# A change to a kernel

A Trainium2 kernel in raw Bass. Each change is traced through the code before it is run; then its result is given, and at the end why.

## The inputs

From the reference program:

~~~python
kernel_name = 'mk_vit_tower_postln_d2_tok_img256_r4_8ef08d'
~~~

The reference program's inputs, by name, type and shape:

~~~text
x: float32 [64, 1, 84, 84]
L0_tok_W: float32 [7, 64]
L0_tok_b: float32 [64]
L0_attn_Q: float32 [64, 64]
L0_attn_K: float32 [64, 64]
L0_attn_V: float32 [64, 64]
L0_ffn_Wr: float32 [64, 8]
L0_ffn_br: float32 [8]
L0_ffn_W1: float32 [8, 64, 64]
L0_ffn_b1: float32 [8, 64]
L0_ffn_g1: float32 [8, 64]
L0_ffn_be1: float32 [8, 64]
L0_ffn_m1: float32 [8, 64]
L0_ffn_v1: float32 [8, 64]
L0_ffn_W2: float32 [8, 64, 64]
L0_ffn_b2: float32 [8, 64]
L0_ffn_g2: float32 [8, 64]
L0_ffn_be2: float32 [8, 64]
L0_ffn_m2: float32 [8, 64]
L0_ffn_v2: float32 [8, 64]
L0_ffn_Wo: float32 [8, 64, 64]
L0_ffn_bo: float32 [8, 64]
L1_attn_E: float32 [64, 256]
L1_attn_Dx: float32 [256, 64]
L1_attn_Dy: float32 [256, 64]
L1_ffn_W_gat: float32 [64, 16]
L1_ffn_att_src: float32 [4, 4]
L1_ffn_att_dst: float32 [4, 4]
L1_ffn_b_gat: float32 [16]
L1_ffn_ln_gamma: float32 [16]
L1_ffn_ln_beta: float32 [16]
L1_ffn_W1: float32 [4, 64, 128]
L1_ffn_b1: float32 [4, 128]
L1_ffn_W2: float32 [4, 128, 64]
L1_ffn_b2: float32 [4, 64]
L1_ffn_edge_index: int32 [2, 262144]
~~~

## The kernel

This version passes the check below. Parts that the changes do not touch are left out, as marked.

~~~python
from contextlib import ExitStack
import numpy as np
import concourse.bass as bass
from concourse import mybir
ALU = mybir.AluOpType
ACT = mybir.ActivationFunctionType
F32 = mybir.dt.float32
BF16 = mybir.dt.bfloat16
I32 = mybir.dt.int32
AX_X = mybir.AxisListType.X
B, IMG = 64, 84
T, D = 64, 64
NTOK = B * T
P = 128
NC = NTOK // P
TILE = 512
NT = NTOK // TILE
CPT = TILE // P
EXP0, NPAIR = 8, 4
NSTATE, NH2 = 256, 2
EXP1, HID1 = 4, 128
HEADS = 4
LN_EPS, BN_EPS, L1_EPS, DECAY = 1e-5, 1e-3, 1e-12, 0.97
# ... lines 24 to 41 left out
PART = 256
ROW = 24
BIG = 1e30
MAP_OPS = [(0, 0), (1, 0), (0, 1), (1, 1), (3, 2), (2, 3), (3, 3)]
def resize_matrix(n):
    inv = n / 8.0
# ... lines 48 to 94 left out
class Steps:
    def __init__(self, eng, sem, base=0):
        self.eng, self.sem, self.base, self.n = eng, sem, base, 0
    def then(self, ins):
        self.mark(ins)
        self.wait()
    def wait(self):
        self.eng.wait_ge(self.sem, self.base + self.n)
    def close(self, per):
        assert self.n < per
        self.wait()
        self.eng.sem_inc(self.sem, per - self.n)
    def mark(self, ins):
        ins.then_inc(self.sem, 1)
        self.n += 1
        return self.n
class Shared:
    def __init__(self):
        self.semaphores = []
def stage(nc, G):
    st = ExitStack()
    st.sb = lambda name, shape, dt=F32: st.enter_context(nc.sbuf_tensor(name, shape, dt))
    st.sem = lambda name: new_semaphore(nc, G, name)
    return st
def new_semaphore(nc, G, name):
    G.semaphores.append(nc.alloc_semaphore(name=name))
# ... lines 121 to 124 left out
    nc.all_engine_barrier()
    G.semaphores = []
# ... lines 127 to 197 stand in the diff
def tokens_and_counts(nc, G, A):
    with stage(nc, G) as st:
        X = st.sb("images", [IMG, B, IMG])
        two = st.sb("col_ops_then_rows_done", [IMG, 8 * NOP * IMG])
        cols = two[0:NMAP, :].rearrange("m (q w) -> m q w", w=IMG)
        Y = two[:, 0:NOP * B * 8].rearrange("w (v b i) -> w v b i", v=NOP, b=B)
        rows = st.sb("row_ops", [IMG, NOP * 8])
        Wm = st.sb("embed_w", [NMAP, D])
        bias = st.sb("embed_b", [D, 1])
# ... lines 207 to 226 left out
        par_in = st.sem("embed_params_in")
# ... lines 228 to 233 left out
        e_in, c_in, own = st.sem("edges_in"), st.sem("hist_consts_in"), st.sem("counts_dve_steps")
# ... lines 235 to 242 left out
        with nc.Block() as block:
            @block.sync
            def _(sp):
                sp.dma_start(e_i[:, 0, :], ev[0]).then_inc(e_in, 16)
                sp.dma_start(e_i[:, 1, :], ev[1]).then_inc(e_in, 16)
                sp.dma_start(rows[:, :], A["c_rows"]).then_inc(par_in, 16)
# ... lines 249 to 337 left out
            def _(dve):
# ... lines 339 to 377 left out
                o.wait()
# ... lines 379 to 381 left out
                o.wait()
# ... lines 383 to 422 left out
def attention0_and_sort(nc, G, A):
    with stage(nc, G) as st:
# ... lines 425 to 430 stand in the diff
        other = st.sb("other_image", [P, P])
        S = st.sb("scores", [P, NC, P])
# ... lines 433 to 437 left out
        R = st.sb("attn_sum", [P, NC, D])
        par_in = st.sem("attn0_params_in")
# ... lines 440 to 443 left out
        t_mm, t_act = st.sem("probs_turned"), st.sem("probs_t_kept")
# ... lines 445 to 451 stand in the diff
        upto = st.sb("upto", [P, P], BF16)
# ... lines 453 to 474 left out
        tri_s, own0, own, hot_s = (st.sem("triangles"), st.sem("sort_dve_setup"), st.sem("sort_dve_steps"),
# ... lines 476 to 481 left out
        cand, both = G.keys[:, 0:CAND], G.keys[:, :]
        scat_last = st.sem("slots_written_0")
        with nc.Block() as block:
# ... lines 485 to 503 left out
            def _(sp):
                sp.dma_start(Qw[:, :], A["L0_attn_Q"]).then_inc(par_in, 16)
                sp.dma_start(Kw[:, :], A["L0_attn_K"]).then_inc(par_in, 16)
                sp.dma_start(IV[:, 0:D], A["c_ident"][0:D, 0:D]).then_inc(par_in, 16)
                sp.dma_start(IV[:, D:2 * D], A["L0_attn_VT"]).then_inc(par_in, 16)
                sp.dma_start(other[:, :], A["c_other"]).then_inc(par_in, 16)
# ... lines 510 to 514 left out
            def _(pe):
                pe.wait_ge(par_in, 80)
                pe.matmul(G.bank[0][0:D, 0:D], Qw[:, :], Kw[:, :], start=True, stop=True).then_inc(g_mm, 1)
                pe.wait_ge(g_kept, 1)
                for k in range(NT):
                    pe.matmul(G.bank[k][0:D, :], GT[:, :], G.hT[:, k * TILE:(k + 1) * TILE],
                              start=True, stop=True).then_inc(z_mm, 1)
                for k in range(NT):
                    pe.wait_ge(z_act, k + 1)
                    for i in range(CPT):
# ... lines 525 to 530 stand in the diff
                        c = k * CPT + i
                        ins = pe.matmul(G.bank[k][:, i * P:(i + 1) * P], G.hT[:, c * P:(c + 1) * P], IV[:, :],
# ... lines 533 to 535 left out
                pe.wait_ge(hv_act, NT)
                count, total = G.bank[6][:, 0:P], G.bank[7][:, 0:P]
# ... lines 538 to 567 left out
                for k in range(NT):
                    pe.wait_ge(s_exp, (k + 1) * CPT)
# ... lines 570 to 574 left out
                for k in range(4):
                    pe.wait_ge(t_act, NT)
# ... lines 577 to 583 left out
            def _(act):
# ... lines 585 to 597 left out
                for k in range(NT):
                    act.wait_ge(t_mm, k + 1)
                    act.copy(ET[:, k * CPT:(k + 1) * CPT, :], G.bank[k % 6][:, :]).then_inc(t_act, 1)
# ... lines 601 to 603 left out
            def _(dve):
# ... lines 605 to 612 left out
                f0.wait()
# ... lines 614 to 616 left out
                def rounds_of(o, b, work):
                    for j in range(ALWAYS):
                        work(j)
                    o.wait()
                    dve.sem_inc(seen_dve, 1)
                    for js in ASKED:
                        at, j = o.n, js[0]
                        with dve.If(m - b * RB > j):
                            for i in js:
                                work(i)
                            o.wait()
# ... lines 628 to 631 left out
                def sort_batch(o, b):
# ... lines 633 to 650 left out
                    o.wait()
                sort_batch(f0, 0)
# ... lines 653 to 658 stand in the diff
                        c = k * CPT + i
                        ins = dve.tensor_tensor_reduce(out=S[:, c, :], in0=G.bank[k][:, i * P:(i + 1) * P],
                                                       in1=other[:, :], scale=1.0, scalar=-3e38, op0=ALU.add,
                                                       op1=ALU.max, accum_out=rmax[:, c:c + 1])
                        ins.then_inc(s_max, 1)
                    dve.wait_ge(s_max, (k + 1) * CPT)
                    dve.tensor_scalar(nmax[:, k * CPT:(k + 1) * CPT], rmax[:, k * CPT:(k + 1) * CPT], -1.0, None,
                                      ALU.mult).then_inc(s_neg, 1)
                with dve.Fori(0, n) as b:
# ... lines 668 to 684 left out
                    for js in ASKED:
# ... lines 686 to 690 left out
                        with dve.If(m - b * RB < js[0] + 1):
                            dve.wait_ge(own, o.base + here)
                            dve.sem_inc(own, len(js))
                            dve.sem_inc(hot_s, len(js))
                    o.wait()
# ... lines 696 to 712 left out
                    def look_up(j):
                        o.wait()
# ... lines 715 to 720 left out
                    o.wait()
# ... lines 722 to 730 left out
                    with dve.If(n - b < 2):
                        dve.wait_ge(own, o.base + at)
                        dve.sem_inc(own, o.n - at)
# ... lines 734 to 751 left out
                oa.then(dve.reciprocal(rinv[:, :], rsum[:, :]))
                for k in range(4):
                    c = slice(8 * k, 8 * k + 8)
# ... lines 755 to 761 stand in the diff
    with stage(nc, G) as st:
        W1 = st.sb("e0_w1", [D, NPAIR, P])
        W2 = st.sb("e0_w2", [P, NPAIR, P])
        Wo = st.sb("e0_wo", [P, NPAIR, D])
        bo = st.sb("e0_bo", [EXP0, D])
        Wr = st.sb("e0_wr", [D, EXP0])
# ... lines 768 to 784 left out
        R = st.sb("e0_sum", [P, NC, D])
        sq = st.sb("e0_sq", [P, NC, D])
        w_in, zero_s, bn_in = st.sem("e0_weights_in"), st.sem("e0_zeroed"), st.sem("e0_bn_in")
        w2_in = st.sem("e0_w2_in")
        own, var_s, std_s, ab_s = st.sem("e0_dve_steps"), st.sem("e0_bn_var"), st.sem("e0_bn_std"), st.sem("e0_bn_fold")
        feat_s, log_mm, neg_s, exp_s = st.sem("e0_feat_s"), st.sem("e0_log_mm"), st.sem("e0_neg"), st.sem("e0_exp")
        gate_s, gT_mm, gT_s, rep_mm, rep_s = (st.sem("e0_gate_s"), st.sem("e0_gt_mm"), st.sem("e0_gt_s"),
                                              st.sem("e0_rep_mm"), st.sem("e0_rep_s"))
# ... lines 793 to 800 stand in the diff
            def _(pool):
                pool.memset(W2[:, :, :], 0.0).then_inc(zero_s, 1)
                scatter_last_batch(G, A, pool, G.middle_written, range(EARLY, MIDDLE))
            @block.sync
            def _(sp):
                sp.dma_start(W1[:, :, :].rearrange("d q (e h) -> d (q e) h", e=2),
                             A["L0_ffn_W1"].rearrange("e d h -> d e h")).then_inc(w_in, 16)
                sp.dma_start(Wo[:, :, :], A["L0_ffn_Wo"].rearrange("(q e) h d -> (e h) q d", e=2)).then_inc(w_in, 16)
                sp.dma_start(bo[:, :], A["L0_ffn_bo"]).then_inc(w_in, 16)
                sp.dma_start(Wr[:, :], A["L0_ffn_Wr"]).then_inc(w_in, 16)
                sp.dma_start(br[:, :], A["L0_ffn_br"].rearrange("(o e) -> o e", o=1)).then_inc(w_in, 16)
                sp.dma_start(pick[:, :, :], A["c_pick"]).then_inc(w_in, 16)
                sp.wait_ge(zero_s, 1)
                w2v = A["L0_ffn_W2"].rearrange("(q e) h k -> e h q k", e=2)
                for e in range(2):
                    sp.dma_start(W2[e * D:(e + 1) * D, :, e * D:(e + 1) * D], w2v[e]).then_inc(w2_in, 16)
# ... lines 817 to 819 left out
            def _(pe):
                pe.wait_ge(w_in, 96)
# ... lines 822 to 824 left out
                pe.matmul(G.bank[7][:, 0:EXP0], ones[:, :], br[:, :], start=False, stop=True).then_inc(log_mm, 1)
                pe.wait_ge(gate_s, 1)
                pe.transpose(G.bank[6][0:EXP0, 0:P], gate[:, :], G.ident[:, :]).then_inc(gT_mm, 1)
# ... lines 828 to 833 left out
                def layer1(n):
# ... lines 835 to 837 left out
                    pe.matmul(G.bank[n % 2][:, :], W1[:, q, :], G.hT[:, k * TILE:(k + 1) * TILE], start=True,
                              stop=True).then_inc(l1_mm, 1)
                def layer2(n):
                    pe.wait_ge(l1_s, n + 1)
                    if n >= 2:
                        pe.wait_ge(l2_s, n - 1)
# ... lines 844 to 849 stand in the diff
                    for i in range(CPT):
                        to = G.bank[4 + k % 2][:, i * D:(i + 1) * D]
                        for q in range(NPAIR):
                            pe.matmul(to, H2w[:, k % 2, q, i * P:(i + 1) * P], Wo[:, q, :], start=(q == 0), stop=False)
                        ins = pe.matmul(to, gT[:, :], bo[:, :], start=False, stop=True)
# ... lines 855 to 866 left out
            def _(act):
                for i in (1, 2):
                    act.wait_ge(bn_in, 160)
                    act.wait_ge(var_s, 1)
                    act.activation(par[f"t{i}"][:, :], par[f"v{i}"][:, :], ACT.Sqrt,
                                   bias=bn_eps[:, 0:1]).then_inc(std_s, 1)
# ... lines 873 to 877 left out
                for n in range(N + 1):
                    if n < N:
# ... lines 880 to 882 left out
                        act.activation(H1[:, n % 2, :], G.bank[n % 2][:, :], ACT.Relu, bias=par["B1"][:, n % 4:n % 4 + 1],
                                       scale=par["A1"][:, n % 4:n % 4 + 1]).then_inc(l1_s, 1)
                    if n >= 1:
# ... lines 886 to 889 left out
                        act.activation(H2[:, m % 2, :], G.bank[2 + m % 2][:, :], ACT.Relu,
                                       bias=par["B2"][:, m % 4:m % 4 + 1],
                                       scale=par["A2"][:, m % 4:m % 4 + 1]).then_inc(l2_s, 1)
                ln.scalar(act, G.ln_eps[:, 0:1])
                tf.scalar(act, G)
            def residual(dve, k):
                dve.wait_ge(o_mm, k + 1)
# ... lines 897 to 902 stand in the diff
                dve.memset(bn_eps[:, :], BN_EPS).then_inc(var_s, 1)
                dve.memset(ones[:, :], 1.0).then_inc(feat_s, 1)
                o.then(dve.tensor_reduce(feat[:, 0, :], G.hT[:, :].rearrange("d (b f) -> d f b", f=T), AX_X, ALU.add))
# ... lines 906 to 908 left out
                for i in "12":
                    A_, B_, t_ = par["A" + i], par["B" + i], par["t" + i]
                    o.then(dve.reciprocal(A_[:, :], t_[:, :]))
                    o.then(dve.tensor_tensor(A_[:, :], A_[:, :], par["g" + i][:, :], ALU.mult))
# ... lines 913 to 918 stand in the diff
                dve.wait_ge(exp_s, 1)
                o.then(dve.reciprocal(gi[:, :], gs[:, :]))
                dve.tensor_scalar(gate[:, :], gate[:, :], gi[:, 0:1], None, ALU.mult).then_inc(gate_s, 1)
                dve.wait_ge(gT_mm, 1)
                dve.tensor_copy(gT[:, :], G.bank[6][0:EXP0, 0:P]).then_inc(gT_s, 1)
                dve.wait_ge(rep_mm, 1)
                o.then(dve.tensor_copy(wrep[:, :, :], G.bank[7][:, 64:64 + NPAIR * T]))
                for n in range(NT * NPAIR):
# ... lines 927 to 930 left out
                    dve.tensor_tensor(H2w[:, k % 2, q, :].rearrange("p (b f) -> p b f", f=T),
                                      H2[:, n % 2, :].rearrange("p (b f) -> p b f", f=T),
                                      wrep[:, q:q + 1, :].to_broadcast([P, TILE // T, T]), ALU.mult).then_inc(gw_s, 1)
# ... lines 934 to 942 stand in the diff
def sort_list(G, dve, o, rounds, seen=None):
    for j in rounds:
        top = G.sorted[:, 8 * j:8 * j + 8]
        o.then(dve.max(top, G.raw[:, :]))
        if seen is not None:
# ... lines 948 to 955 left out
def attention1(nc, G, A):
    with stage(nc, G) as st:
        DxT = st.sb("dx_t", [D, NSTATE])
        DyT = st.sb("dy_t", [D, NSTATE])
        Ew = st.sb("e_w", [P, NH2, D])
        decay = st.sb("decay", [P, P])
        pick = st.sb("pick_chunk", [P, 2 * NC - 1])
        X = st.sb("state_x", [P, NH2, NTOK])
        CH = [NC, P]
# ... lines 965 to 970 left out
        total = st.sb("step_total", CH)
        rates = st.sb("step_rates", [NC, 2, P])
        SM = st.sb("masked_scores", [P, NC, P])
        lnv = st.sb("lnv", [P, NC, D])
        xa = st.sb("xa", [P, NC, D])
        xb = st.sb("xb", [P, NC, D])
        par_in = st.sem("attn1_params_in")
        ones_s = st.sem("attn1_ones")
        u_mm, u_s, sum_mm = st.sem("u_mm"), st.sem("u_relu"), st.sem("sum_mm")
        own, x_s = st.sem("attn1_dve_steps"), st.sem("state_x_ready")
        Wg = st.sb("gat_w", [D, ROW])
        att = st.sb("gat_att", [D, 2, HEADS * EXP1])
        wa = st.sb("gat_w_att", [D, 2, HEADS * EXP1])
        w_in, wg_s, tab_mm, tab_s = (st.sem("gat_weights_in"), st.sem("gat_w_ready"), st.sem("table_mm"),
                                     st.sem("table_kept"))
        G.table_out = st.sem("table_out")
        gt_s = st.sem("gathered_zeroed")
# ... lines 988 to 1001 stand in the diff
                scatter_last_batch(G, A, pool, scat, range(MIDDLE, RB))
# ... lines 1003 to 1008 left out
            def _(sp):
                sp.dma_start(DxT[:, :], A["L1_attn_DxT"]).then_inc(par_in, 16)
                sp.dma_start(DyT[:, :], A["L1_attn_DyT"]).then_inc(par_in, 16)
                sp.dma_start(Ew[:, :, :], A["L1_attn_ET"].rearrange("(g p) d -> p g d", g=NH2)).then_inc(par_in, 16)
                sp.dma_start(decay[:, :], A["c_decay"]).then_inc(par_in, 16)
                sp.dma_start(Wg[:, 0:16], A["L1_ffn_W_gat"]).then_inc(w_in, 16)
                for i, n in enumerate((A["L1_ffn_att_src"], A["L1_ffn_att_dst"])):
                    sp.dma_start(att[:, i, :], n.rearrange("(o h) e -> o (h e)", o=1).to_broadcast([D, 16])
                                 ).then_inc(w_in, 16)
# ... lines 1018 to 1022 left out
            def _(pe):
                pe.wait_ge(par_in, 64)
# ... lines 1025 to 1042 left out
                sums(NT - 1).then_inc(sum_mm, 1)
# ... lines 1044 to 1053 left out
                for k in range(NT):
                    pe.wait_ge(x_s, k + 1)
                    if k >= 4:
                        pe.wait_ge(sm_s, k - 3)
                    for i in range(CPT):
                        c = slice((k * CPT + i) * P, (k * CPT + i + 1) * P)
                        for g in range(NH2):
                            ins = pe.matmul(G.bank[4 + k % 4][:, i * P:(i + 1) * P], X[:, g, c], X[:, g, c],
                                            start=(g == 0), stop=(g == NH2 - 1))
                    ins.then_inc(st_mm, 1)
                    if k + 2 < NT:
# ... lines 1065 to 1071 stand in the diff
                    ins.then_inc(a_mm, 1)
                ta.tensor(pe, G)
                for k in range(NT):
                    pe.wait_ge(ta.kept_dve if k % 2 else ta.kept_act, k // 2 + 1)
                    for g in range(NH2):
                        n = 2 * k + g
                        if n == 0:
                            ta.wait(pe)
                        if n >= 8:
                            pe.wait_ge(y_s, n - 7)
                        pe.matmul(G.bank[n % 8][:, :], DyT[:, g * P:(g + 1) * P], G.hT[:, k * TILE:(k + 1) * TILE],
                                  start=True, stop=True).then_inc(y_mm, 1)
# ... lines 1084 to 1089 stand in the diff
                            ins = pe.matmul(G.bank[k][:, i * D:(i + 1) * D], X[:, g, c * P:(c + 1) * P], Ew[:, g, :],
                                            start=(g == 0), stop=(g == NH2 - 1))
                    ins.then_inc(v_mm, 1)
                th.tensor(pe, G)
                pe.wait_ge(wg_s, 1)
                for h in range(2):
                    pe.wait_ge(th.kept_act, 2 * h + 2)
                    pe.wait_ge(th.kept_dve, 2 * h + 2)
                    for i in range(16):
                        c = 16 * h + i
                        ins = pe.matmul(G.bank[h][:, i * ROW:(i + 1) * ROW], G.hT[:, c * P:(c + 1) * P], Wg[:, :],
                                        start=True, stop=True)
                    ins.then_inc(tab_mm, 1)
            @block.scalar
# ... lines 1104 to 1116 stand in the diff
            def _(dve):
# ... lines 1118 to 1125 stand in the diff
                dve.tensor_reduce(Wg[:, 16:24], wa[:, :, :].rearrange("d s (h e) -> d (s h) e", e=EXP1), AX_X,
                                  ALU.add).then_inc(wg_s, 1)
# ... lines 1128 to 1130 left out
                o.wait()
# ... lines 1132 to 1142 left out
                o.wait()
# ... lines 1144 to 1149 left out
                o.wait()
# ... lines 1151 to 1155 left out
                def mask(k):
                    dve.wait_ge(st_mm, k + 1)
                    dve.tensor_tensor(SM[:, k * CPT:(k + 1) * CPT, :],
                                      G.bank[4 + k % 4][:, :].rearrange("p (c t) -> p c t", t=P),
                                      decay[:, :].unsqueeze(1).to_broadcast([P, CPT, P]), ALU.mult).then_inc(sm_s, 1)
                for k in range(NT):
                    dve.wait_ge(spread_mm, k + 1)
                    for h in range(2):
# ... lines 1164 to 1169 left out
                        o.wait()
# ... lines 1171 to 1174 left out
                    o.wait()
                    dve.sem_inc(x_s, 1)
                    if k:
                        mask(k - 1)
                mask(NT - 1)
# ... lines 1180 to 1207 stand in the diff
                    dve.wait_ge(tab_mm, h + 1)
                    dve.tensor_copy(G.tab[:, 16 * h:16 * h + 16, :], G.bank[h][:, 0:16 * ROW].rearrange(
                        "p (c f) -> p c f", f=ROW)).then_inc(tab_s, 1)
def graph_fill(nc, G, A):
    with stage(nc, G) as st:
# ... lines 1213 to 1219 left out
        own, idx_s, out_s, iota_s = (st.sem("fill_dve_steps"), st.sem("fill_index_ready"), st.sem("fill_written"),
                                     st.sem("fill_iota"))
        done, seen = st.sem("fill_done"), st.sem("fill_index_seen")
        per = PART // 8
# ... lines 1224 to 1262 left out
def graph_and_experts(nc, G, A):
    with stage(nc, G) as st:
        sb, sem = st.sb, st.sem
        W1 = sb("e1_w1", [D, EXP1, HID1])
        b1 = sb("e1_b1", [HID1, EXP1])
# ... lines 1268 to 1274 stand in the diff
        row_i = sb("list_row_i", [P, NC], I32)
        rowf = sb("list_row", [P, NC])
# ... lines 1277 to 1293 left out
        R = sb("segment_rows", [P, PART, ROW])
# ... lines 1295 to 1305 left out
        before = sb("expert_before", [P, 16])
# ... lines 1307 to 1310 left out
        par_in, iota_s, own0, own = sem("gat_params_in"), sem("list_iotas"), sem("graph_dve_setup"), sem("graph_dve_steps")
# ... lines 1312 to 1324 left out
        with nc.Block() as block:
            @block.sync
            def _(sp):
                sp.wait_ge(G.table_out, 16)
                sp.dma_start(G.far[:, :], A["table"][FAR:FAR + 1, :].to_broadcast([P, ROW])).then_inc(far_in, 16)
                sp.dma_start(W1[:, :, :], A["L1_ffn_W1"].rearrange("e d h -> d e h")).then_inc(e_in, 16)
                sp.dma_start(b1[:, :], A["L1_ffn_b1T"]).then_inc(e_in, 16)
                sp.dma_start(W2[:, :, :], A["L1_ffn_W2"].rearrange("e h d -> h e d")).then_inc(e_in, 16)
                for i in range(2):
                    sp.dma_start(b2[:, i, :], A["L1_ffn_b2"].rearrange("(o e) d -> o (e d)", o=1)).then_inc(e_in, 16)
                for n, a in (("bias", A["L1_ffn_b_gat"]), ("gamma", A["L1_ffn_ln_gamma"]), ("beta", A["L1_ffn_ln_beta"])):
                    sp.dma_start(gp[n][:, :], a.rearrange("(o f) -> o f", o=1).to_broadcast([P, 16])).then_inc(par_in, 16)
                sp.dma_start(before[:, :], A["c_before"]).then_inc(par_in, 16)
                n = passes(sp)
                with sp.Fori(0, n) as k:
# ... lines 1340 to 1343 left out
                    sp.dma_start(A["ends"].rearrange("(p s) f -> p s f", p=P), R[:, :, :]).then_inc(rows_out, 16)
# ... lines 1345 to 1367 left out
            @block.tensor
            def _(pe):
# ... lines 1370 to 1375 stand in the diff
                        if n >= 2:
                            pe.wait_ge(x_s, n - 1)
                        pe.matmul(G.bank[6 + h][:, :], ones[:, :], b2[:, :, :].rearrange("o i f -> o (i f)"),
                                  start=True, stop=True)
                        for i in range(2):
                            for e in range(EXP1):
# ... lines 1382 to 1385 left out
                for k in range(NT):
                    for e in range(EXP1):
                        n = k * EXP1 + e
                        if n >= EXP1:
                            pe.wait_ge(gelu_s, n - EXP1 + 1)
# ... lines 1391 to 1395 left out
            def keep_experts(act, k):
                for n in (2 * k, 2 * k + 1):
                    act.wait_ge(l2_mm, n + 1)
                    act.copy(G.xo[:, 2 * n:2 * n + 2, :], G.bank[6 + n % 2][:, :]).then_inc(x_s, 1)
            @block.scalar
            def _(act):
                act.wait_ge(nd_s, 1)
                act.activation(zz[:, 0:2, :, :], zz[:, 0:2, :, :], ACT.Exp).then_inc(ne_s, 1)
                act.wait_ge(e_in, 80)
# ... lines 1405 to 1423 left out
                act.activation(s3[:, :], s2[:, :], ACT.Sqrt, bias=G.ln_eps[:, 0:1], scale=1.0 / 16).then_inc(std_b, 1)
# ... lines 1425 to 1427 left out
            def _(dve):
                o = Steps(dve, own0)
# ... lines 1430 to 1435 stand in the diff
                o.mark(dve.memset(cont[:, 0:1], 0.0))
                o.mark(dve.memset(contb[:, PART - 1:PART], 0.0))
# ... lines 1438 to 1440 left out
                o.mark(dve.tensor_copy(den[:, :, :], G.n_far[:, :].unsqueeze(2).to_broadcast([P, NC, HEADS])))
# ... lines 1442 to 1447 left out
                def merge(f, step):
# ... lines 1449 to 1451 left out
                    f.wait()
# ... lines 1453 to 1455 left out
                    f.wait()
                    for i in range(2):
                        f.mark(dve.tensor_tensor(zz[:, i, :, :], lr[i][:, :, :], lr[2][:, :, :], ALU.subtract))
                    f.wait()
# ... lines 1460 to 1554 left out
                o.then(dve.tensor_tensor(agg[:, :, :], agg[:, :, :], gp["bias"][:, :].unsqueeze(1).to_broadcast(b16),
                                         ALU.add))
# ... lines 1557 to 1593 left out
def combine(nc, G, A):
    with stage(nc, G) as st:
        R = st.sb("mix", [P, NC, D])
        Y = st.sb("mix_tmp", [P, NC, D])
        own, own_p, out_s, mixed = (st.sem("mix_dve_steps"), st.sem("mix_pool_steps"), st.sem("out_written"),
                                    st.sem("mixed_by_pool"))
        ln = LayerNorm(st, "ln4", R, G.tm, Y)
# ... lines 1601 to 1606 left out
        with nc.Block() as block:
            @block.gpsimd
            def _(pool):
                mix(pool, Steps(pool, own_p), LG - 1)
                pool.sem_inc(mixed, 1)
            @block.vector
            def _(dve):
# ... lines 1614 to 1623 stand in the diff
            @block.sync
            def _(sp):
                for g in range(LG):
                    sp.wait_ge(ln.normed, g + 1)
                    sp.dma_start(A["out"].rearrange("b t d -> (b t) d").rearrange("(c p) d -> p c d", p=P)[
                        :, g * LC:(g + 1) * LC, :], G.tm[:, g * LC:(g + 1) * LC, :]).then_inc(out_s, 16)
                sp.wait_ge(out_s, 16 * LG)
def program(nc, A):
# ... lines 1632 to 1634 left out
    G = Shared()
    with stage(nc, G) as st:
        G.bank = [st.enter_context(nc.psum_tensor(f"bank{i}", [P, TILE], F32)) for i in range(8)]
        G.hT = st.sb("h_features", [D, NTOK])
        G.ident = st.sb("ident", [P, P])
        G.ln_eps = st.sb("ln_eps", [P, 1])
        G.rounds = st.sb("sort_rounds", [P, 1], I32)
        G.wide = st.sb("keys_are_left", [P, 1], I32)
        G.batches = st.sb("sort_batches", [P, 1], I32)
        G.slot_key = st.sb("slot_key", [P, SORTED])
        G.slot_idx = st.sb("slot_index", [P, SORTED], I32)
        G.passes = st.sb("graph_passes", [P, 1], I32)
# ... lines 1647 to 1652 stand in the diff
        G.raw = st.sb("list_raw", [P, PART])
        G.sorted = st.sb("list_sorted", [P, PART])
        G.key_i = st.sb("list_key_i", [P, PART], I32)
        G.place_i = st.sb("list_place_i", [P, PART], I32)
        G.src_i = st.sb("list_src_i", [P, PART], I32)
# ... lines 1658 to 1660 left out
        G.gathered = st.sb("gathered", [P, PART, ROW])
        G.tab = st.sb("node_rows_own", [P, NC, ROW])
        attention1(nc, G, A)
        graph_fill(nc, G, A)
        G.far = st.sb("far_row", [P, ROW])
        G.gates = st.sb("gates", [P, NC, EXP1])
        G.xo = st.sb("expert_out", [P, NC, EXP1 * D])
# ... lines 1668 to 1701 left out
~~~

## The check

Each version is built for the chip and then run in the instruction-level simulator with its race detector on. The run must end, and the outputs must be finite and agree with the reference within bounds. A version can fail by a data race, a semaphore race, a deadlock, NaN or inf, wrong values, a read of memory that it has not written, or a refusal by the build. The simulator fills memory that was never written with NaN and refuses most reads of bytes that still belong to an earlier tile.

## Change 1, to the kernel above

~~~diff
--- before.py
+++ after.py
@@ -127,71 +127,76 @@
 LG = 4
 LC = NC // LG
 class LayerNorm:
-    def __init__(self, st, name, x, out, sq, xc=None):
-        self.src, self.out, self.sq = x, out, sq
-        self.x = x if xc is None else xc
+    def __init__(self, st, name, x, out, sq):
+        self.x, self.out, self.sq = x, out, sq
         self.sum = st.sb(name + "_sum", [P, NC])
-        self.var = st.sb(name + "_var", [P, NC])
-        self.centred = st.sem(name + "_centred")
+        self.std = st.sb(name + "_std", [P, NC])
+        self.inv = st.sb(name + "_inv", [P, NC])
+        self.x_ready = st.sem(name + "_x_ready")
         self.squared = st.sem(name + "_squared")
-        self.var_ready = st.sem(name + "_var_ready")
+        self.sum_ready = st.sem(name + "_sum_ready")
         self.std_ready = st.sem(name + "_std_ready")
         self.normed = st.sem(name + "_normed")
         self.own = st.sem(name + "_dve_steps")
     def vector(self, dve):
-        self.centre(dve)
-        self.normalise(dve)
-    def centre(self, dve, groups=range(LG)):
-        if groups[0] == 0:
-            self.steps = Steps(dve, self.own)
-        own = self.steps
-        for g in groups:
-            c = slice(g * LC, (g + 1) * LC)
-            own.then(dve.tensor_reduce(self.sum[:, c], self.src[:, c, :], AX_X, ALU.add))
-            dve.scalar_tensor_tensor(out=self.x[:, c, :], in0=self.sum[:, c].unsqueeze(2).to_broadcast([P, LC, D]),
-                                     scalar=-1.0 / D, in1=self.src[:, c, :], op0=ALU.mult,
-                                     op1=ALU.add).then_inc(self.centred, 1)
-    def normalise(self, dve):
-        own = self.steps
+        self.add_squares(dve)
+        self.sum_ready_for_act(dve)
+        self.scale(dve)
+    def add_squares(self, dve):
+        self.steps = Steps(dve, self.own)
         for g in range(LG):
             c = slice(g * LC, (g + 1) * LC)
             dve.wait_ge(self.squared, g + 1)
-            dve.tensor_reduce(self.var[:, c], self.sq[:, c, :], AX_X, ALU.add).then_inc(self.var_ready, 1)
+            ins = dve.tensor_reduce(self.sum[:, c], self.sq[:, c, :], AX_X, ALU.add)
+            self.steps.mark(ins)
+    def sum_ready_for_act(self, dve):
+        self.steps.wait()
+        dve.sem_inc(self.sum_ready, 1)
+    def scale(self, dve):
         dve.wait_ge(self.std_ready, 1)
-        own.then(dve.reciprocal(self.sum[:, :], self.var[:, :]))
+        self.steps.then(dve.reciprocal(self.inv[:, :], self.std[:, :]))
         for g in range(LG):
             c = slice(g * LC, (g + 1) * LC)
             dve.tensor_tensor(self.out[:, c, :], self.x[:, c, :],
-                              self.sum[:, c].unsqueeze(2).to_broadcast([P, LC, D]),
+                              self.inv[:, c].unsqueeze(2).to_broadcast([P, LC, D]),
                               ALU.mult).then_inc(self.normed, 1)
-    def scalar(self, act, eps):
+    def squares(self, act):
         for g in range(LG):
             c = slice(g * LC, (g + 1) * LC)
-            act.wait_ge(self.centred, g + 1)
+            act.wait_ge(self.x_ready, g + 1)
             act.activation(self.sq[:, c, :], self.x[:, c, :], ACT.Square).then_inc(self.squared, 1)
-        act.wait_ge(self.var_ready, LG)
-        act.activation(self.var[:, :], self.var[:, :], ACT.Sqrt, bias=eps, scale=1.0 / D).then_inc(self.std_ready, 1)
+    def root(self, act, eps):
+        act.wait_ge(self.sum_ready, 1)
+        act.activation(self.std[:, :], self.sum[:, :], ACT.Sqrt, bias=eps, scale=1.0 / D).then_inc(self.std_ready, 1)
+    def scalar(self, act, eps):
+        self.squares(act)
+        self.root(act, eps)
+def centre(dve, own, x, total, shape):
+    own.then(dve.tensor_reduce(total, x, AX_X, ALU.add))
+    own.then(dve.scalar_tensor_tensor(out=x, in0=total.unsqueeze(len(shape) - 1).to_broadcast(shape), scalar=-1.0 / D,
+                                      in1=x, op0=ALU.mult, op1=ALU.add))
 class ToFeatures:
-    def __init__(self, st, name, src, dst, ready, ready_per_group):
-        self.src, self.dst, self.ready, self.per = src, dst, ready, ready_per_group
+    def __init__(self, st, name, src, dst, ready, bank0=0):
+        self.src, self.dst, self.ready, self.bank0 = src, dst, ready, bank0
         self.turned = st.sem(name + "_turned")
         self.kept_act = st.sem(name + "_kept_by_act")
         self.kept_dve = st.sem(name + "_kept_by_dve")
+    def bank(self, G, k):
+        return G.bank[(self.bank0 + k) % 8]
     def tensor(self, pe, G):
         for k in range(NT):
-            if self.per:
-                pe.wait_ge(self.ready, k * CPT // LC + 1)
+            pe.wait_ge(self.ready, k * CPT // LC + 1)
             for i in range(CPT):
-                ins = pe.transpose(G.bank[k][0:D, i * P:(i + 1) * P], self.src[:, k * CPT + i, :], G.ident[:, :])
+                ins = pe.transpose(self.bank(G, k)[0:D, i * P:(i + 1) * P], self.src[:, k * CPT + i, :], G.ident[:, :])
             ins.then_inc(self.turned, 1)
     def scalar(self, act, G):
         for k in range(0, NT, 2):
             act.wait_ge(self.turned, k + 1)
-            act.copy(self.dst[:, k * TILE:(k + 1) * TILE], G.bank[k][0:D, :]).then_inc(self.kept_act, 1)
+            act.copy(self.dst[:, k * TILE:(k + 1) * TILE], self.bank(G, k)[0:D, :]).then_inc(self.kept_act, 1)
     def vector(self, dve, G):
         for k in range(1, NT, 2):
             dve.wait_ge(self.turned, k + 1)
-            dve.tensor_copy(self.dst[:, k * TILE:(k + 1) * TILE], G.bank[k][0:D, :]).then_inc(self.kept_dve, 1)
+            dve.tensor_copy(self.dst[:, k * TILE:(k + 1) * TILE], self.bank(G, k)[0:D, :]).then_inc(self.kept_dve, 1)
     def wait(self, eng):
         eng.wait_ge(self.kept_act, NT // 2)
         eng.wait_ge(self.kept_dve, NT // 2)
@@ -425,6 +430,8 @@
         Qw = st.sb("q_w", [D, D])
         Kw = st.sb("k_w", [D, D])
         IV = st.sb("ident_v", [D, 2 * D])
+        IVs = st.sb("ident_v_sum", [D, 2])
+        iv_s = st.sem("ident_v_centred")
         GT = st.sb("g_t", [D, D])
         Z = st.sb("z", [D, NTOK])
         HV = st.sb("h_and_v", [P, NC, 2 * D])
@@ -445,7 +452,7 @@
         o_mm = st.sem("attn_out_mm")
         own_a = st.sem("attn0_dve_steps")
         ln = LayerNorm(st, "ln0", R, G.tm, S[:, 0:NC // 2, :].rearrange("p c (u d) -> p (c u) d", u=2))
-        tf = ToFeatures(st, "ln0_turn", G.tm, G.hT, ln.normed, True)
+        tf = ToFeatures(st, "ln0_turn", G.tm, G.hT, ln.normed)
         iota = st.sb("bins_iota", [P, P], BF16)
         later_f = st.sb("later_f32", [P, P])
         later = st.sb("later", [P, P], BF16)
@@ -525,6 +532,7 @@
                         c = slice((k * CPT + i) * P, (k * CPT + i + 1) * P)
                         ins = pe.matmul(G.bank[k][:, i * P:(i + 1) * P], Z[:, c], G.hT[:, c], start=True, stop=True)
                     ins.then_inc(s_mm, 1)
+                pe.wait_ge(iv_s, 2)
                 for k in range(NT):
                     pe.wait_ge(s_max, (k + 1) * CPT)
                     for i in range(CPT):
@@ -653,6 +661,7 @@
                 oa = Steps(dve, own_a)
                 dve.memset(G.ln_eps[:, :], LN_EPS)
                 dve.wait_ge(par_in, 80)
+                centre(dve, Steps(dve, iv_s), IV[:, :].rearrange("i (u d) -> i u d", u=2), IVs[:, :], [D, 2, D])
                 for k in range(NT):
                     dve.wait_ge(s_mm, k + 1)
                     for i in range(CPT):
@@ -755,7 +764,7 @@
                     dve.wait_ge(o_mm, k + 1)
                     oa.then(dve.tensor_tensor(R[:, c, :], G.bank[k][:, :].rearrange("p (c d) -> p c d", d=D),
                                              rinv[:, c].unsqueeze(2).to_broadcast([P, 8, D]), ALU.mult))
-                    oa.then(dve.tensor_tensor(R[:, c, :], R[:, c, :], HV[:, c, 0:D], ALU.add))
+                    dve.tensor_tensor(R[:, c, :], R[:, c, :], HV[:, c, 0:D], ALU.add).then_inc(ln.x_ready, 1)
                 ln.vector(dve)
                 tf.vector(dve, G)
 def experts0(nc, G, A):
@@ -793,8 +802,12 @@
         l1_mm, l1_s, l2_mm, l2_s, gw_s, o_mm, o_s = (st.sem("e0_l1_mm"), st.sem("e0_l1_relu"), st.sem("e0_l2_mm"),
                                                      st.sem("e0_l2_relu"), st.sem("e0_gated"), st.sem("e0_out_mm"),
                                                      st.sem("e0_out_kept"))
+        Wos = st.sb("e0_wo_sum", [P, NPAIR])
+        bos = st.sb("e0_bo_sum", [EXP0, 1])
+        wo_s = st.sem("e0_out_weights_centred")
         ln = LayerNorm(st, "ln1", R, G.tm, sq)
-        tf = ToFeatures(st, "ln1_turn", G.tm, G.hT, ln.normed, True)
+        mean_sq = st.sb("mean_square_of_ln1", [P, NC])
+        tf = ToFeatures(st, "ln1_turn", G.tm, G.hT, ln.normed)
         G.middle_written = st.sem("slots_written_1")
         with nc.Block() as block:
             @block.gpsimd
@@ -844,6 +857,8 @@
                     pe.matmul(G.bank[2 + n % 2][:, :], W2[:, n % NPAIR, :], H1[:, n % 2, :], start=True,
                               stop=True).then_inc(l2_mm, 1)
                 def out(k):
+                    if k == 0:
+                        pe.wait_ge(wo_s, 4)
                     pe.wait_ge(gw_s, NPAIR * (k + 1))
                     if k >= 2:
                         pe.wait_ge(o_s, k - 1)
@@ -897,6 +912,9 @@
                 c = slice(k * CPT, (k + 1) * CPT)
                 dve.tensor_tensor(R[:, c, :], G.bank[4 + k % 2][:, 0:CPT * D].rearrange("p (c d) -> p c d", d=D),
                                   G.tm[:, c, :], ALU.add).then_inc(o_s, 1)
+                if k % 2:
+                    dve.wait_ge(o_s, k + 1)
+                    dve.sem_inc(ln.x_ready, 1)
             @block.vector
             def _(dve):
                 o = Steps(dve, own)
@@ -913,6 +931,10 @@
                     o.then(dve.tensor_tensor(B_[:, :], par["b" + i][:, :], par["m" + i][:, :], ALU.subtract))
                     o.then(dve.tensor_tensor(B_[:, :], B_[:, :], A_[:, :], ALU.mult))
                     dve.tensor_tensor(B_[:, :], B_[:, :], par["be" + i][:, :], ALU.add).then_inc(ab_s, 1)
+                dve.wait_ge(w_in, 96)
+                w = Steps(dve, wo_s)
+                centre(dve, w, Wo[:, :, :], Wos[:, :], [P, NPAIR, D])
+                centre(dve, w, bo[:, :].unsqueeze(1), bos[:, :], [EXP0, 1, D])
                 dve.wait_ge(log_mm, 1)
                 o.then(dve.tensor_copy(glog[:, :], G.bank[7][:, 0:EXP0]))
                 dve.tensor_reduce(gm[:, :], glog[:, :], AX_X, ALU.max, negate=True).then_inc(neg_s, 1)
@@ -934,9 +956,12 @@
                     if q == NPAIR - 1 and k >= 1:
                         residual(dve, k - 1)
                 residual(dve, NT - 1)
-                dve.wait_ge(o_s, NT)
                 ln.vector(dve)
                 tf.vector(dve, G)
+                o.then(dve.tensor_tensor(mean_sq[:, :], ln.inv[:, :], ln.inv[:, :], ALU.mult))
+                o.then(dve.scalar_tensor_tensor(out=mean_sq[:, :], in0=ln.sum[:, :], scalar=1.0 / D, in1=mean_sq[:, :],
+                                                op0=ALU.mult, op1=ALU.mult))
+                o.then(dve.tensor_copy(G.mean_sq[:, :], mean_sq[:, :]))
 def load_list(G, A, eng, k, list_in):
     eng.dma_start(G.raw[:, :], A["slots"].rearrange("(p s) o -> p (s o)", p=P)[:, bass.ds(k * PART, PART)]
                   ).then_inc(list_in, 16)
@@ -988,14 +1013,17 @@
         scat, all_out = st.sem("slots_written_2"), st.sem("all_slots_written")
         list_in, rate_s, spread_mm = (st.sem("first_list_in"), st.sem("rates_ready"),
                                                st.sem("rates_spread"))
-        st_mm, sm_s, a_mm, a_s = st.sem("st_mm"), st.sem("sm_masked"), st.sem("a_mm"), st.sem("a_kept")
-        y_mm, y_s, v_mm, v_s = st.sem("y_mm"), st.sem("y_s"), st.sem("v_mm"), st.sem("v_kept")
-        lnv_n = LayerNorm(st, "lnv_n", G.tm, lnv, xb, xc=xa)
-        lna = LayerNorm(st, "lna_n", xa, xb, lnv)
-        lnw = LayerNorm(st, "lnw_n", xa, xb, lnv)
-        lnh = LayerNorm(st, "lnh_n", xa, G.tm, lnv)
-        ta = ToFeatures(st, "a_turn", xb, G.hT, lna.normed, True)
-        th = ToFeatures(st, "ln3_turn", G.tm, G.hT, lnh.normed, True)
+        st_mm, sm_s, a_mm = st.sem("st_mm"), st.sem("sm_masked"), st.sem("a_mm")
+        y_mm, y_s, v_mm = st.sem("y_mm"), st.sem("y_s"), st.sem("v_mm")
+        lna = LayerNorm(st, "lna_n", xa, None, lnv)
+        lnw = LayerNorm(st, "lnw_n", xb, xa, lnv)
+        lnh = LayerNorm(st, "lnh_n", xb, G.tm, lnv)
+        v_rate, v_std = st.sb("lnv_rate", [P, NC]), st.sb("lnv_std", [P, NC])
+        v_std_s, v_normed = st.sem("lnv_std_ready"), st.sem("lnv_normed")
+        Ews = st.sb("e_w_sum", [P, NH2])
+        ew_s = st.sem("e_w_centred")
+        ta = ToFeatures(st, "a_turn", xa, G.hT, lna.x_ready, bank0=4)
+        th = ToFeatures(st, "ln3_turn", G.tm, G.hT, lnh.normed)
         with nc.Block() as block:
             @block.gpsimd
             def _(pool):
@@ -1065,7 +1093,7 @@
                         spread(k + 2)
                 for k in range(4):
                     pe.wait_ge(sm_s, 2 * k + 2)
-                    pe.wait_ge(lnv_n.normed, k + 1)
+                    pe.wait_ge(v_normed, k + 1)
                     for i in range(8):
                         c = 8 * k + i
                         ins = pe.matmul(G.bank[k][:, i * D:(i + 1) * D], SM[:, c, :], lnv[:, c, :], start=True, stop=True)
@@ -1084,6 +1112,7 @@
                 for k in range(4):
                     if k == 0:
                         pe.wait_ge(y_s, 16)
+                        pe.wait_ge(ew_s, 2)
                     for i in range(8):
                         c = 8 * k + i
                         for g in range(NH2):
@@ -1104,13 +1133,16 @@
             def _(act):
                 for n in range(2 * NT):
                     if n == 4:
-                        lnv_n.scalar(act, G.ln_eps[:, 0:1])
+                        act.activation(v_std[:, :], G.mean_sq[:, :], ACT.Sqrt, bias=G.ln_eps[:, 0:1]
+                                       ).then_inc(v_std_s, 1)
                     act.wait_ge(u_mm, n + 1)
                     act.activation(X[:, n % 2, (n // 2) * TILE:(n // 2 + 1) * TILE], G.bank[n % 4][:, :],
                                    ACT.Relu).then_inc(u_s, 1)
-                lna.scalar(act, G.ln_eps[:, 0:1])
                 ta.scalar(act, G)
-                lnw.scalar(act, G.ln_eps[:, 0:1])
+                lna.squares(act)
+                lnw.squares(act)
+                act.wait_ge(lnw.sum_ready, 1)
+                act.activation(lnw.std[:, :], lnw.sum[:, :], ACT.Sqrt).then_inc(lnw.std_ready, 1)
                 lnh.scalar(act, G.ln_eps[:, 0:1])
                 th.scalar(act, G)
             @block.vector
@@ -1118,8 +1150,14 @@
                 o = Steps(dve, own)
                 o.then(dve.memset(pick[:, :], 0.0))
                 dve.memset(pick[:, NC - 1:NC], 1.0).then_inc(ones_s, 1)
-                lnv_n.centre(dve)
-                lnv_n.normalise(dve)
+                dve.wait_ge(v_std_s, 1)
+                o.then(dve.reciprocal(v_rate[:, :], v_std[:, :]))
+                for g in range(LG):
+                    c = slice(g * LC, (g + 1) * LC)
+                    dve.tensor_tensor(lnv[:, c, :], G.tm[:, c, :], v_rate[:, c].unsqueeze(2).to_broadcast([P, LC, D]),
+                                      ALU.mult).then_inc(v_normed, 1)
+                dve.wait_ge(par_in, 64)
+                centre(dve, Steps(dve, ew_s), Ew[:, :, :], Ews[:, :], [P, NH2, D])
                 dve.wait_ge(w_in, 48)
                 o.then(dve.tensor_tensor(wa[:, :, :], att[:, :, :], Wg[:, 0:16].unsqueeze(1).to_broadcast([D, 2, 16]),
                                          ALU.mult))
@@ -1180,28 +1218,35 @@
                 for k in range(4):
                     dve.wait_ge(a_mm, k + 1)
                     dve.tensor_copy(xa[:, 8 * k:8 * k + 8, :], G.bank[k][:, :].rearrange("p (c d) -> p c d", d=D)
-                                    ).then_inc(a_s, 1)
-                dve.wait_ge(a_s, 4)
-                lna.vector(dve)
+                                    ).then_inc(lna.x_ready, 1)
                 ta.vector(dve, G)
                 for n in range(2 * NT):
                     x = X[:, n % 2, (n // 2) * TILE:(n // 2 + 1) * TILE]
                     dve.wait_ge(y_mm, n + 1)
                     dve.scalar_tensor_tensor(out=x, in0=G.bank[n % 8][:, :], scalar=0.0, in1=x, op0=ALU.max,
                                              op1=ALU.mult).then_inc(y_s, 1)
+                lna.add_squares(dve)
+                lna.steps.wait()
+                lna.steps.then(dve.tensor_scalar(lna.sum[:, :], lna.sum[:, :], LN_EPS / D, LN_EPS * LN_EPS, ALU.mult,
+                                                 ALU.add))
                 late = np.array_split(np.arange(EARLY_SORT, PART // 8), 3)
                 for k in range(4):
                     if k:
                         sort_list(G, dve, o, [int(j) for j in late[k - 1]])
                     dve.wait_ge(v_mm, k + 1)
-                    dve.tensor_copy(xa[:, 8 * k:8 * k + 8, :], G.bank[k][:, :].rearrange("p (c d) -> p c d", d=D)
-                                    ).then_inc(v_s, 1)
-                dve.wait_ge(v_s, 4)
-                lnw.centre(dve)
+                    dve.tensor_copy(xb[:, 8 * k:8 * k + 8, :], G.bank[k][:, :].rearrange("p (c d) -> p c d", d=D)
+                                    ).then_inc(lnw.x_ready, 1)
                 read_list(G, dve, o)
-                lnw.normalise(dve)
-                dve.wait_ge(lnw.normed, LG)
-                o.then(dve.tensor_tensor(xa[:, :, :], xb[:, :, :], G.tm[:, :, :], ALU.add))
+                lnw.add_squares(dve)
+                lnw.steps.wait()
+                lnw.steps.then(dve.scalar_tensor_tensor(out=lnw.sum[:, :], in0=lnw.sum[:, :], scalar=1.0 / D,
+                                                        in1=lna.sum[:, :], op0=ALU.mult, op1=ALU.add))
+                lnw.sum_ready_for_act(dve)
+                lnw.scale(dve)
+                for g in range(LG):
+                    c = slice(g * LC, (g + 1) * LC)
+                    dve.wait_ge(lnw.normed, g + 1)
+                    dve.tensor_tensor(xb[:, c, :], xa[:, c, :], G.tm[:, c, :], ALU.add).then_inc(lnh.x_ready, 1)
                 lnh.vector(dve)
                 th.vector(dve, G)
                 for h in range(2):
@@ -1268,7 +1313,9 @@
         W2 = sb("e1_w2", [HID1, EXP1, D])
         b2 = sb("e1_b2", [1, 2, EXP1 * D])
         ones = sb("e1_ones", [1, P])
+        W2s, b2s = sb("e1_w2_sum", [HID1, EXP1]), sb("e1_b2_sum", [1, 2 * EXP1])
         e_in, far_in, ones_s = sem("e1_weights_in"), sem("far_row_in"), sem("e1_ones_ready")
+        w2_s = sem("e1_out_weights_centred")
         l1_mm, gelu_s, l2_mm, x_s = sem("e1_l1_mm"), sem("e1_gelu"), sem("e1_l2_mm"), sem("e1_out_kept")
         thr_i = sb("node_thresholds_i", [P, NC], I32)
         thr = sb("node_thresholds", [P, NC])
@@ -1370,6 +1417,8 @@
                 pe.wait_ge(e_in, 80)
                 pe.wait_ge(ones_s, 1)
                 def layer2(k):
+                    if k == 0:
+                        pe.wait_ge(w2_s, 4)
                     pe.wait_ge(gelu_s, EXP1 * (k + 1))
                     for h in range(2):
                         n = 2 * k + h
@@ -1430,6 +1479,10 @@
                 dve.sem_inc(list_ready, 1)
                 dve.sem_inc(sort_s, RPP)
                 dve.memset(ones[:, :], 1.0).then_inc(ones_s, 1)
+                dve.wait_ge(e_in, 80)
+                w = Steps(dve, w2_s)
+                centre(dve, w, W2[:, :, :], W2s[:, :], [HID1, EXP1, D])
+                centre(dve, w, b2[:, :, :].rearrange("o i (e d) -> o (i e) d", d=D), b2s[:, :], [1, 2 * EXP1, D])
                 dve.wait_ge(iota_s, 2)
                 o.mark(dve.tensor_copy(thr[:, :], thr_i[:, :]))
                 o.mark(dve.tensor_copy(rowf[:, :], row_i[:, :]))
@@ -1614,10 +1667,10 @@
                 o = Steps(dve, own)
                 for g in range(LG - 1):
                     mix(dve, o, g)
-                    ln.centre(dve, (g,))
+                    dve.sem_inc(ln.x_ready, 1)
                 dve.wait_ge(mixed, 1)
-                ln.centre(dve, (LG - 1,))
-                ln.normalise(dve)
+                dve.sem_inc(ln.x_ready, 1)
+                ln.vector(dve)
             @block.scalar
             def _(act):
                 ln.scalar(act, G.ln_eps[:, 0:1])
@@ -1647,6 +1700,7 @@
         G.groups = st.sb("first_groups", [P, 1], I32)
         G.n_bin = st.sb("n_bin", [P, 1])
         G.n_far = st.sb("n_far", [P, NC])
+        G.mean_sq = st.sb("mean_square_of_tokens", [P, NC])
         G.keys = st.sb("edge_keys_then_tokens", [P, CAND + EW])
         G.tm = G.keys[:, 0:NC * D].rearrange("p (c d) -> p c d", d=D)
         tokens_and_counts(nc, G, A)
~~~

### Trace

1. Hunks in order.
   - LayerNorm: `xc` and centring go; tiles `sum/std/inv`, semaphores `x_ready`, `sum_ready`. A free function `centre` appears. ToFeatures gains `bank0` and always waits.
   - attention0: `IVs`, `iv_s`; PE waits `iv_s` 2; DVE centres IV; the last R add increments `ln.x_ready`.
   - experts0: `Wos`, `bos`, `wo_s`, `mean_sq`; PE waits `wo_s` 4 in `out(0)`; `residual` increments `x_ready` on odd k; `G.mean_sq` is written.
   - attention1: `lnv_n` is replaced by `v_std`/`v_rate`; `lna` no longer normalises; `ta` turns xa in banks 4 to 7 then 0 to 3; `Ew` is centred; xa and xb swap roles.
   - graph_and_experts: W2 and b2 centred, `w2_s`. combine: `x_ready` in place of centring. program: `G.mean_sq`.

2. LayerNorm counts. `squares` waits `x_ready` 1..4 and gives `squared` 1..4. `add_squares` waits each and marks `own` 1..4; `steps.wait()` waits 4, then `sem_inc(self.sum_ready, 1)`. Act's root waits 1 and writes `std`; DVE waits `std_ready`, and the reciprocal takes `own` to 5. Each tile is written before it is read, and each count is met in one way only.

3. Is dropping the mean legal at ln0? HV = hT.T @ IV, where IV is [ident | VT]. `centre` over "i (u d) -> i u d" removes the mean along the 64 outputs of both halves, so `HV[:, c, 0:D]` is centred h and the other half is centred V. Probabilities and `rinv` mix whole rows, so R has zero mean. Shapes: `IVs` [64,2], `unsqueeze(2)` gives [64,2,1], broadcast to [64,2,64]. DVE has `wait_ge(par_in, 80)` before it, and five loads include both halves of IV. PE reads IV after `iv_s` 2, which the two `then` calls supply. Can PE block DVE there? The wait follows all `s_mm` increments, and DVE centres before it needs any. No cycle.

4. ln0 squares may now start after the first R group. `sq` is S[:, 0:16], the old scores. Could PE still be transposing S? PE has `pe.wait_ge(t_act, NT)` before the output products, and `t_act` follows `t_mm`, so all transposes finished before `o_mm` 1. The first `x_ready` is after that. R itself: the scaling has `oa.then`, the add carries `x_ready`, and DVE reaches R again only after `squared`. Ordered.

5. experts0. `w_in` 96 is six loads: W1, Wo, bo, Wr, br, pick. Two `centre` calls give `wo_s` 4, the number PE awaits. `bo.unsqueeze(1)` is [8,1,64] and `bos` [8,1] becomes [8,1,1]; legal. SP waits `zero_s` only after those six, so DVE's new wait cannot lock. `residual` for k = 1, 3, 5, 7 waits `o_s` 2, 4, 6, 8 and raises `x_ready` to 1..4; a group is 8 chunks, two k's. The removed `wait_ge(o_s, NT)` equals the last of these. The residual G.tm is a normalised, zero-mean row, and Wo and bo are centred, so the sum is centred.

6. `mean_sq` is inv² · sum/D, which is the mean square of ln1's output. Each step uses `o.then`; `inv` was waited on, and `sum` is only read by Act. `G.mean_sq` is complete before the final copy's wait returns, and attention1 opens its own stage later. Act there reads it with `bias=G.ln_eps`, giving the sqrt of variance plus eps. This matches a second LayerNorm of zero-mean tokens.

7. attention1 start. DVE waits `v_std_s`, which Act issues at n == 4 after four `u_mm`. PE's first four products need nothing after that point in DVE's printed code; lines 1025 to 1042 are left out, but the removed `lnv_n` made DVE wait on Act at this same n == 4. `v_normed` rises 1..4 and PE waits k + 1 for k = 0..3. Ew: `par_in` 64 covers its load, `ew_s` reaches 2, and PE waits 2 before the first Ew product.

8. Banks of `ta`. k = 0 writes bank 4 after `x_ready` 1. Were banks 4 to 7 still being read by `mask`? PE passed `sm_s` 8 before the last `a_mm`. k = 4 writes bank 0 after `x_ready` 3, so the copy of bank 0 has finished; k = 5 bank 1 likewise; k = 6 and 7 use banks 2 and 3 after `x_ready` 4. Act reads banks 4, 6, 0, 2 and DVE 5, 7, 1, 3, each after `turned`. The y products start after `ta.wait(pe)`, so all eight banks are released.

9. Unnormalised a: are the values still right? With r = 1/sqrt(var_a + eps), relu commutes with r > 0, so v carries a missing factor r. LN(r·v) = v / sqrt(var_v + eps·(var_a + eps)). The code forms `sum·LN_EPS/D + LN_EPS²`, then adds `lnw.sum/D`, and Act takes a bare Sqrt. Equal. a is a token mix of zero-mean lnv rows, and centred Ew makes v zero-mean.

10. Reuse of lnv, xa, xb. `lna.squares` writes lnv after Act finished `ta.scalar`, whose `turned` 7 follows every a product on PE. `lnw.squares` rewrites it after `lnw.x_ready`, which DVE issues after `lna.steps.wait()`. `lnh` likewise follows `lnw.steps.wait()`. `lnw.scale` writes xa: PE's transposes ended by `turned` 8, and Act's reads by `lna.squared` 4. The xb add waits `lnw.normed` g + 1, which covers the read of the same xb group, and Act's read ended by `squared`. `lnh.scale` writes G.tm after all four adds. Act's order (ta, lna, lnw, root, lnh, th) meets DVE's order (ta, y, lna sums, v, lnw, lnh) without a cycle, since `lna.squares` needs only `x_ready` already given.

11. graph_and_experts: `e_in` 80 is W1, b1, W2 and twice b2. SP issues these after `table_out` alone. b2 as [1,8,64] with `b2s` [1,8] fits; `w2_s` reaches 4 and PE waits 4 in `layer2(0)`, before both the b2 and W2 products.

12. combine: `sem_inc(ln.x_ready, 1)` follows `mix`, whose body is left out. The old `centre` read R on DVE directly after it, and the Trainium skill's Vector page says same-engine order does not protect such a read; pool also signals `mixed` right after the same function. So its end must wait. G.tm is overwritten only after `squared` 4, which needs pool's `mixed`.

13. Growth is about 128 bytes per small tile, so no sum is formed. A pass is forecast. The riskiest new access is `ta` writing banks 0 to 3 while xa copies drain; `pe.wait_ge(self.ready, k * CPT // LC + 1)` closes it. What remains is unseen callers and precision.

Verdict before the run: it passes the check (chance of passing: 88 in 100).

### Result

The version passed the check. It also gave the right result on a Trainium2 chip.

## Why change 1 passed

A near version failed with a data race:

~~~text
PsumBankConflict: PSUM bank conflict (core 0): PE WRITE(bank1) and the earlier DVE READ(bank1) both use PSUM bank 1, partitions 0-31, and nothing orders them: the earlier instruction is DVE instruction #1862 and engine PE is only synchronized with DVE instructions through #1861.
Prior Instruction I-9257 : DVE TensorCopy wait:S[a_mm]>=2 out=[dt.float32@xa_set+512:[[2048, 128], [1, 512]]] in=[dt.float32@bank1_set:[[512, 128], [1, 512]]]  update:S[lna_n_x_ready]++1
[cut]
~~~

From that version to this one (the hunks that bear on the fault; 3 others are left out):

~~~diff
--- before.py
+++ after.py
@@ -177,24 +177,25 @@
                                       in1=x, op0=ALU.mult, op1=ALU.add))
 class ToFeatures:
-    def __init__(self, st, name, src, dst, ready, ready_per_group):
-        self.src, self.dst, self.ready, self.per = src, dst, ready, ready_per_group
+    def __init__(self, st, name, src, dst, ready, bank0=0):
+        self.src, self.dst, self.ready, self.bank0 = src, dst, ready, bank0
         self.turned = st.sem(name + "_turned")
         self.kept_act = st.sem(name + "_kept_by_act")
         self.kept_dve = st.sem(name + "_kept_by_dve")
+    def bank(self, G, k):
+        return G.bank[(self.bank0 + k) % 8]
     def tensor(self, pe, G):
         for k in range(NT):
-            if self.per:
-                pe.wait_ge(self.ready, k * CPT // LC + 1)
+            pe.wait_ge(self.ready, k * CPT // LC + 1)
             for i in range(CPT):
-                ins = pe.transpose(G.bank[k][0:D, i * P:(i + 1) * P], self.src[:, k * CPT + i, :], G.ident[:, :])
+                ins = pe.transpose(self.bank(G, k)[0:D, i * P:(i + 1) * P], self.src[:, k * CPT + i, :], G.ident[:, :])
             ins.then_inc(self.turned, 1)
     def scalar(self, act, G):
         for k in range(0, NT, 2):
             act.wait_ge(self.turned, k + 1)
-            act.copy(self.dst[:, k * TILE:(k + 1) * TILE], G.bank[k][0:D, :]).then_inc(self.kept_act, 1)
+            act.copy(self.dst[:, k * TILE:(k + 1) * TILE], self.bank(G, k)[0:D, :]).then_inc(self.kept_act, 1)
     def vector(self, dve, G):
         for k in range(1, NT, 2):
             dve.wait_ge(self.turned, k + 1)
-            dve.tensor_copy(self.dst[:, k * TILE:(k + 1) * TILE], G.bank[k][0:D, :]).then_inc(self.kept_dve, 1)
+            dve.tensor_copy(self.dst[:, k * TILE:(k + 1) * TILE], self.bank(G, k)[0:D, :]).then_inc(self.kept_dve, 1)
     def wait(self, eng):
         eng.wait_ge(self.kept_act, NT // 2)
@@ -1022,6 +1023,6 @@
         Ews = st.sb("e_w_sum", [P, NH2])
         ew_s = st.sem("e_w_centred")
-        ta = ToFeatures(st, "a_turn", xa, G.hT, lna.x_ready, True)
-        th = ToFeatures(st, "ln3_turn", G.tm, G.hT, lnh.normed, True)
+        ta = ToFeatures(st, "a_turn", xa, G.hT, lna.x_ready, bank0=4)
+        th = ToFeatures(st, "ln3_turn", G.tm, G.hT, lnh.normed)
         with nc.Block() as block:
             @block.gpsimd
~~~

`ta` now turns raw `xa`, so PE can reach the first transposes while DVE still drains the a products from banks 0 to 3. Its wait, `pe.wait_ge(self.ready, k * CPT // LC + 1)`, counts source groups and not banks: k = 0 to 7 wait for `lna.x_ready` 1, 1, 2, 2, 3, 3, 4, 4. DVE's copy of bank k brings that semaphore to k + 1.

The near version wrote `G.bank[k]`. At k = 1 PE had seen only `x_ready` 1, the copy of bank 0, while bank 1's copy brings 2. The message names this pair: `PE WRITE(bank1)` against `DVE READ(bank1)`, with PE synchronized through #1861 and the copy being #1862. By the same count banks 2 and 3 were exposed too (not run).

With `bank0=4`, k = 0 to 3 use banks 4 to 7, whose `mask` reads ended at `sm_s` 8, which PE awaits before its last a products. Banks 0 to 3 come at k = 4 to 7, behind `x_ready` 3, 3, 4, 4, so each copy has completed.

The PSUM skill page supplies the rule: two engines must not access one bank and quadrant at once, and the hardware does not arbitrate.

The trace in hindsight. The forecast was right. Step 8 decided it: it asked who still held banks 4 to 7, closed that with `sm_s` 8, and matched k = 4 to 7 with `x_ready` 3, 3, 4, 4. Step 13 named the same access as the riskiest. Step 12 rests on the left-out body of `mix`: "So its end must wait" is an inference. Step 7 leans on left-out PE lines, with the removed `lnv_n` wait as its support. The pass agrees with both and with the algebra of step 9 within the check's bounds; the hidden lines remain unread.

To carry over. When a normalisation between a PSUM drain and the next PE write is removed, recount for each bank whether the remaining wait covers that bank's drain: a wait that counts source groups can be met while a later bank is still being read.
